# A change to a kernel

A Trainium2 kernel in raw Bass. Each change is traced through the code before it is run; then its result is given, and at the end why.

## The inputs

From the reference program:

~~~python
kernel_name = 'mk_cond_seq_d2_seqx_r8_97dd11'
~~~

The reference program's inputs, by name, type and shape:

~~~text
x: float32 [16, 128, 144]
cond_1152: float32 [16, 144]
L0_cond_W_qkv: float32 [144, 432]
L0_cond_b_qkv: float32 [432]
L0_cond_W_proj: float32 [144, 144]
L0_cond_b_proj: float32 [144]
L0_cond_W_fc1: float32 [144, 576]
L0_cond_b_fc1: float32 [576]
L0_cond_W_fc2: float32 [576, 144]
L0_cond_b_fc2: float32 [144]
L0_cond_W_ada: float32 [144, 864]
L0_cond_b_ada: float32 [864]
L1_cond_P: float32 [144, 64]
L1_cond_W: float32 [2016, 144]
L1_cond_b: float32 [2016]
~~~

## The kernel

This version passes the check below. Parts that the changes do not touch are left out, as marked.

~~~python
from contextlib import ExitStack
from math import factorial
import concourse.bass as bass
from concourse import mybir
ALU = mybir.AluOpType
ACT = mybir.ActivationFunctionType
AX = mybir.AxisListType
F32 = mybir.dt.float32
BF16 = mybir.dt.bfloat16
I32 = mybir.dt.int32
class Links:
    def __init__(self, eng, sem, apart=None):
        self.eng, self.sem, self.base, self.n, self.apart = eng, sem, 0, 0, apart
    def link(self, ins):
        self.n += 1
        ins.then_inc(self.sem, 1)
        wait(self.eng, self.sem, self.base + self.n, self.apart)
    def mark(self, ins):
        self.n += 1
        ins.then_inc(self.sem, 1)
        return self.n
    def need(self, mark):
        wait(self.eng, self.sem, self.base + mark, self.apart)
# ... lines 24 to 38 left out
def wait(eng, sem, value, apart=None):
    if isinstance(value, int) and value <= 0:
        return
    eng.wait_ge(sem, value)
    if apart is not None and not isinstance(value, int):
        eng.sem_inc(apart, 1)
def adaln_block_then_rotation(nc, x, cond, W_qkv, b_qkv, W_proj, b_proj, W_fc1, b_fc1, W_fc2, b_fc2,
                              W_ada, b_ada, P, W, bvec, gates_dram, out):
    B, L, C = x.shape
    H = 16
    D = C // H
    FF = W_fc1.shape[1]
    RD = P.shape[1]
# ... lines 52 to 57 left out
    NC = B // 2
    FK = FF // 128
    FR = FF - 128 * FK
    NQ = B // 4
# ... lines 62 to 64 left out
    VS, VO = 48, 16
# ... lines 66 to 70 left out
    with ExitStack() as ctx:
        def sb(name, shape, dt=F32):
            return ctx.enter_context(nc.sbuf_tensor(name, shape, dt))
        def sem(name):
            return ctx.enter_context(nc.semaphore(name))
        banks = ctx.enter_context(nc.psum_tensor("banks", [128, 8, 512], F32))
        bank = [banks[:, i, :] for i in range(8)]
        x_all = sb("x_all", [128, B, C])
# ... lines 79 to 92 left out
        halves = sb("halves", [128, 128])
        upper = sb("upper", [128, RD])
        negmask = sb("negmask", [128, RD])
# ... lines 96 to 102 stand in the diff
        sP1, sP2 = sb("sP1", [C1, 2, NC]), sb("sP2", [128, 2, NC])
        mod1, mod2 = sb("mod1", [C1, 4, B]), sb("mod2", [C2, 4, B])
        gates_sb = sb("gates_sb", [B, 2 * C])
# ... lines 106 to 112 stand in the diff
        kstk = sb("kstk", [128, H, SL])
# ... lines 114 to 131 left out
        M_all = sb("M_all", [128, B // 2, C])
        UT, UTr = sb("UT", [128, C]), sb("UTr", [RD, 4, 32])
        U1, U2m = sb("U1", [C1, RD]), sb("U2m", [128, 4, RD])
        group = sb("group", [128, 4])
# ... lines 136 to 146 stand in the diff
        Dm = sb("Dm", [128, NC, RD])
        Xm = sb("Xm", [128, NC, RD])
        Ym = sb("Ym", [128, NC, RD])
        N1, N2, N3 = sb("N1", [128, NC, RD]), sb("N2", [128, NC, RD]), sb("N3", [128, NC, RD])
        evenL, evenH = sb("evenL", [128, NC, RD]), sb("evenH", [128, NC, RD])
        oddL, oddH = sb("oddL", [128, NC, RD]), sb("oddH", [128, NC, RD])
        rowsq = sb("rowsq", [128, NC])
        fro = sb("fro", [128, NC])
# ... lines 155 to 159 left out
        s_ldc, s_lda, s_ldb, s_ldq, s_ldp, s_ldm, s_ldP = (
# ... lines 161 to 171 left out
        s_LP, s_L, s_LTp, s_rsq, s_frp, s_anyp, s_flag = (
            sem(n) for n in ("s_LP", "s_L", "s_LTp", "s_rsq", "s_frp", "s_anyp", "s_flag"))
        s_Bs, s_Np, s_N, s_ev, s_od, s_high, s_Y, s_X, s_Xp, s_xsp, s_xs, s_xd, s_R, s_Bm, s_fro = (
            sem(n) for n in ("s_Bs", "s_Np", "s_N", "s_ev", "s_od", "s_high", "s_Y", "s_X", "s_Xp", "s_xsp", "s_xs", "s_xd", "s_R", "s_Bm", "s_fro"))
        s_Gp, s_Z, s_var1, s_rstd1, s_var2, s_rstd2 = (
# ... lines 177 to 179 left out
            sem(n) for n in ("s_xn", "s_xnT", "s_hT", "s_qkv", "s_stk", "s_V", "s_kT", "s_KT", "s_qT", "s_QT", "s_S", "s_max",
                             "s_qmT", "s_qz", "s_QM", "s_ST", "s_E", "s_pv", "s_O", "s_Ot", "s_on", "s_OnT", "s_oT", "s_proj",
                             "s_pr", "s_x1", "s_st1"))
        s_zm, s_Grow, s_Gstep, s_root, s_Brow, s_Bstep = (
            sem(n) for n in ("s_zm", "s_Grow", "s_Gstep", "s_root", "s_Brow", "s_Bstep"))
        s_diag, s_dred, s_usc, s_ETp, s_ET, s_UTp, s_UT, s_Up, s_U, s_Mp, s_M = (
            sem(n) for n in ("s_diag", "s_dred", "s_usc", "s_ETp", "s_ET", "s_UTp", "s_UT", "s_Up", "s_U", "s_Mp", "s_M"))
# ... lines 187 to 193 stand in the diff
            return within(b, -2, B - 3)
        def prepares(b):
            return within(b, -1, B - 2)
        def scoring(b):
            return within(b, 0, B - 1)
        def weighing(b):
            return within(b, 1, B)
# ... lines 201 to 211 left out
        def only(b, step):
            return isinstance(b, int) and b == step
        ENTRIES, MATRIX, POWER, HALVES, ODD, SQUARE = 2, 5, 7, 10, 11, 12
        def power(b):
            return isinstance(b, int) and POWER <= b < POWER + 3
        def squaring(b):
            return isinstance(b, int) and SQUARE <= b < SQUARE + SQ
# ... lines 219 to 274 left out
        def _(pool):
            lk = Links(pool, o_pool, s_apart[0])
            link = lk.link
# ... lines 278 to 309 left out
            def inverse_roots(first, last, seen, n, done):
                wait(pool, seen, n, s_apart[0])
                var = mv[:, first:last, 1:2].rearrange("p b a -> p (b a)")
# ... lines 313 to 324 stand in the diff
                nc.gpsimd.tensor_tensor(zm[:, :], Z[:, k + 2 * RD:k + 2 * RD + 1], negmask[:, k:k + 1],
# ... lines 326 to 328 left out
                nc.gpsimd.memset(qstk[b % 2][:, :, D:D + 1], 0.0).then_inc(s_qz, 1)
# ... lines 330 to 345 stand in the diff
                        square_root(STEPS[b, q])
# ... lines 347 to 359 stand in the diff
                masked_column(k)
# ... lines 361 to 364 left out
            pool.wait_ge(s_ldm, 16 * (7 + 2 * FK))
# ... lines 366 to 374 left out
        def _(act):
            lk = Links(act, o_act)
            link = lk.link
# ... lines 378 to 386 left out
            def generator_weights(n):
                act.wait_ge(s_wTp, n + 1)
                nc.scalar.activation(wskT1[:, 504 * n:504 * n + 504], bank[2 * (n % 2)][:, 0:504], ACT.Copy).then_inc(s_wTd1, 1)
            def evacuated(M, bk, seen, n, done):
                act.wait_ge(seen, n)
                nc.scalar.activation(M[:, :, :].rearrange("p c n -> p (c n)"), bank[bk][:, :], ACT.Copy).then_inc(done, 1)
# ... lines 393 to 398 stand in the diff
                for t, m, n in ((hT1[:, :], mod1, C1), (hT2[0:C2, :], mod2, C2)):
                    nc.scalar.activation(t, bank[4][0:n, (0 if n == C1 else 128):(128 if n == C1 else 256)], ACT.Identity,
                                         bias=m[:, 0, b:b + 1], scale=m[:, 1, b:b + 1]).then_inc(s_hT, 1)
            def modulated_main(b):
                act.wait_ge(m_xnT, b - 1)
                wait(act, m_fc1, b // 4 - 1)
                nc.scalar.activation(hT1q[b // 4 % 2][:, 128 * (b % 4):128 * (b % 4) + 128], bank[7][:, 0:128], ACT.Identity,
                                     bias=mod1[:, 2, b:b + 1], scale=mod1[:, 3, b:b + 1]).then_inc(m_hT, 1)
# ... lines 407 to 418 left out
            def stacked(b):
# ... lines 420 to 425 left out
                nc.scalar.activation(kstk[:, :, 0:D], per_head(1), ACT.Copy).then_inc(s_stk, 1)
                wait(act, s_pv, 2 * b - 4)
                nc.scalar.activation(V[b % 3][:, :, VO:VO + D], per_head(2), ACT.Copy).then_inc(s_V, 1)
            def exponentials(b, g):
                act.wait_ge(s_ST, 2 * b + g + 1)
                wait(act, s_pv, 2 * b - 1 + g)
# ... lines 432 to 440 stand in the diff
                if prepares(b):
                    modulated(b + 1)
                if closing(b):
# ... lines 444 to 461 stand in the diff
                    evacuated(Xm, 5, s_Xp, b - SQUARE + 1, s_X)
                    evacuated(Ym, 4, s_Xp, b - SQUARE + 1, s_Y)
                if closing(b):
                    act.wait_ge(s_OnT, b - 1)
                    nc.scalar.activation(oT1[:, :], bank[5][:, 0:128], ACT.Copy).then_inc(s_oT, 1)
# ... lines 467 to 475 stand in the diff
            queries_copied(0)
# ... lines 477 to 492 left out
            def z_evacuated(Q):
                act.wait_ge(m_z, Q + 1)
                wait(act, m_rot, Q)
                nc.scalar.activation(zq[:, :], bank[2][:, 0:256], ACT.Copy).then_inc(m_zT, 1)
            for Q in range(NQ):
                for j in range(4):
                    if Q + 1 < NQ:
                        modulated_main(4 * Q + 4 + j)
                    if j == (1 if Q == 0 else 0):
# ... lines 502 to 507 stand in the diff
        @block.vector
        def _(dve):
            lk = Links(dve, o_dve)
            link = lk.link
            TT, TS, STT = nc.vector.tensor_tensor, nc.vector.tensor_scalar, nc.vector.scalar_tensor_tensor
            def flat(t):
                return t[:, :, :].rearrange("p c n -> p (c n)")
# ... lines 515 to 575 left out
            def triangles():
                dve.wait_ge(s_win, 16 * (RD - 1))
                TT(A0[:, :, :], A0[:, :, :], upper[:, :].rearrange("p (a n) -> p a n", a=1).to_broadcast([128, NC, RD]),
                   ALU.mult).then_inc(s_L, 1)
# ... lines 580 to 586 stand in the diff
                if part == 2:
                    nc.vector.tensor_reduce(rowsq[:, :], A0[:, :, :], AX.X, ALU.add).then_inc(s_rsq, 1)
            eye_c = eye2[:, :].rearrange("p (a n) -> p a n", a=1).to_broadcast([128, NC, RD])
            def scaled(part):
                def each(t):
# ... lines 592 to 598 stand in the diff
                if part == 1:
                    link(TT(over[:, :, :], over[:, :, :], each(halving), ALU.mult))
                    link(nc.vector.tensor_reduce(nsc[:, :], over[:, :, :], AX.X, ALU.add))
# ... lines 602 to 635 left out
            def halves_joined(part):
                dve.wait_ge(s_high, 1)
                dve.wait_ge(s_od, 4)
                if part == 0:
                    STT(flat(evenL), bank[5], even(3), flat(evenL), ALU.mult, ALU.add).then_inc(s_ev, 1)
                if part == 1:
                    STT(flat(oddL), bank[4], odd(3), flat(oddL), ALU.mult, ALU.add).then_inc(s_od, 1)
            def exponential(part):
# ... lines 644 to 652 stand in the diff
                    link(nc.vector.memset(rep[:, :, :], 0.0))
                    return
                nc.vector.tensor_copy(rep[:, :, 0:C2], ident[0:C2, 0:C2].rearrange("p (a n) -> p a n", a=1)
                                      .to_broadcast([C2, FK, C2])).then_inc(s_rep, 1)
                nc.vector.tensor_reduce(onerow[:, :], ident[:, C2:128:32], AX.X, ALU.add).then_inc(s_rep, 1)
# ... lines 658 to 670 left out
            def more_squarings_then_R():
# ... lines 672 to 675 left out
                with dve.If(more_squarings > 0):
                    with dve.Fori(0, XSQ) as i:
# ... lines 678 to 684 left out
                        for M, bk, T in ((Xm, 4, A0), (Ym, 5, Dm)):
                            TT(T[:, :, :], bank[bk][:, :].rearrange("p (c n) -> p c n", c=NC), tb, ALU.mult).then_inc(s_xd, 1)
                            TT(M[:, :, :], M[:, :, :], kb, ALU.mult).then_inc(s_xd, 1)
                        wait(dve, s_xd, 8 * i + 6)
                        TT(flat(Xm), flat(Xm), flat(A0), ALU.add).then_inc(s_xd, 1)
                        TT(flat(Ym), flat(Ym), flat(Dm), ALU.add).then_inc(s_xd, 1)
# ... lines 691 to 700 stand in the diff
                dve.wait_ge(s_rstd2, b // 4 + 1)
                TS(xnq[:, b % 4, :], x_all[:, b, 0:C1], mv[:, b, 0:1], rstd[:, b:b + 1],
                   ALU.subtract, ALU.mult).then_inc(m_xn, 1)
                TS(xrq[:, b % 4, :, 0:C2], x_all[:, b:b + 1, C1:C].to_broadcast([128, FK, C2]), mv[:, b, 0:1], rstd[:, b:b + 1],
                   ALU.subtract, ALU.mult).then_inc(m_xn, 1)
# ... lines 706 to 723 left out
            def eliminations(k):
                G, B = k < RD - 1, k > 0
                if B:
                    j, jp = bass.ds(k - 1, 1), bass.ds(k - 1 + 2 * RD, 1)
                    bkk = bank[7][:, jp]
                    dve.wait_ge(s_Brow, k)
# ... lines 730 to 755 stand in the diff
                dve.wait_ge(s_proj, b + 1)
                wait(dve, s_x1, b)
                TT(tmp[:, :], bank[6][:, 256:256 + C], gates[:, b, 0:C], ALU.mult).then_inc(s_pr, 1)
            def statistics(b):
                dve.wait_ge(s_x1, b + 1)
                nc.vector.bn_stats(stats[:, b, :], x_all[:, b, :]).then_inc(s_st1, 1)
# ... lines 762 to 768 left out
            def variances(first, last):
                dve.wait_ge(s_st1, last)
# ... lines 771 to 780 stand in the diff
            def scaled_UT():
                dve.wait_ge(s_UTp, 1)
                dve.wait_ge(s_usc, 1)
                TS(UT[:, :], bank[4][:, 0:C], usc[:, 0:1], None, ALU.mult).then_inc(s_UT, 1)
                TS(UTr[:, :, :], bank[4][0:RD, C - 32:C].rearrange("p (a n) -> p a n", a=1).to_broadcast([RD, 4, 32]),
                   usc[0:RD, 0:1], None, ALU.mult).then_inc(s_UT, 1)
            def U_copied():
                dve.wait_ge(s_Up, 1)
                nc.vector.tensor_copy(U1[:, :], bank[4][:, 0:RD]).then_inc(s_U, 1)
                for j in range(4):
                    TS(U2m[:, j, :], bank[4][:, RD:2 * RD], group[:, j:j + 1], None, ALU.mult).then_inc(s_U, 1)
# ... lines 792 to 797 left out
            def attention(b):
                for q in range(4):
                    if scoring(b) and q % 2 == 0:
                        maximum(b, q // 2)
                    if q == 2 and b == MATRIX:
# ... lines 803 to 810 stand in the diff
                    if (b, q) in STEPS:
                        eliminations(STEPS[b, q])
                    if q == 0 and b == B:
# ... lines 814 to 845 stand in the diff
                        modulated_rest(5)
# ... lines 847 to 880 left out
                        dve.wait_ge(s_gld, 16)
# ... lines 882 to 892 stand in the diff
            generator_weights(1)
# ... lines 894 to 910 left out
            def rotated_added(Q):
                dve.wait_ge(m_rot, Q + 1)
                for n in range(2):
                    two = x_all[:, 4 * Q + 2 * n:4 * Q + 2 * n + 2, :].rearrange("p b c -> p (b c)")
                    TT(two, two, bank[3 + n][:, 0:2 * C], ALU.add).then_inc(m_out, 1)
            for Q in range(NQ):
                if 1 <= Q < NQ - 1:
                    for j in range(4):
                        modulated_rest(4 * Q + 4 + j)
# ... lines 920 to 927 stand in the diff
            for j in range(4):
                x2_made(4 * NQ - 4 + j)
# ... lines 930 to 941 left out
        def _(pe):
            mm = nc.tensor.matmul
# ... lines 944 to 978 left out
            def gate_rows():
                pe.wait_ge(s_mod, 8)
                for n, col in enumerate((2, 5)):
                    dst = bank[3][0:B, 128 + C * n:128 + C * n + C]
# ... lines 983 to 985 left out
            def generator_entries(n):
                dst = bank[5 - n % 2][0:B, 0:504]
# ... lines 988 to 993 left out
            def product(bk, lhs, rhs):
                for c in range(NC):
                    for own, cols in both(c):
                        ins = mm(bank[bk][own, cols], lhs[own, c, :], rhs[own, c, :], start=True, stop=True)
                return ins
            def matrices_T(M, bk, done):
                for c in range(NC):
                    for own, cols in both(c):
                        ins = mm(bank[bk][own, cols], M[own, c, :], eye2[own, :], start=True, stop=True)
                ins.then_inc(done, 1)
# ... lines 1004 to 1010 left out
            def high_halves(b):
# ... lines 1012 to 1014 left out
                pe.wait_ge(s_KT, b + 2)
                pe.wait_ge(s_QT, b + 2)
                product(4, N3, oddH)
                product(5, N3, evenH).then_inc(s_high, 1)
# ... lines 1019 to 1026 stand in the diff
                pe.wait_ge(s_KT, min(b + 2, B))
                pe.wait_ge(s_QT, min(b + 2, B))
                product(5, Ym, Xm)
# ... lines 1030 to 1037 stand in the diff
                pe.wait_ge(s_rep, 1)
                pe.wait_ge(s_mod, 4)
                mm(bank[4][:, 32:32 + 2 * B], rep[:, :, :].rearrange("p a n -> p (a n)"),
                   mod2[:, 2:4, :].rearrange("p k b -> p (k b)"), start=True, stop=True).then_inc(s_repP, 1)
                mm(bank[4][0:32, NC:2 * NC], ones[:, :], over[:, :, 0], start=True, stop=True).then_inc(s_anyp, 1)
            def generator_stage(b):
                if 0 <= b < ENTRIES:
                    pe.wait_ge(s_ldb, 16)
                    pe.wait_ge(s_KT, b + 2)
                    generator_entries(2 * b)
                    pe.wait_ge(s_QT, b + 2)
# ... lines 1049 to 1056 stand in the diff
                    any_and_replicas(b)
                if power(b):
# ... lines 1059 to 1063 left out
                if squaring(b):
                    squared(b)
            def bank5_read(b):
# ... lines 1067 to 1089 stand in the diff
                if b == HALVES:
                    pe.wait_ge(s_od, 5)
                if squaring(b):
                    pe.wait_ge(s_Y, b - SQUARE + 2)
# ... lines 1094 to 1154 left out
            def scores_T(b, g):
                pe.wait_ge(s_QM, b + 1)
                pe.wait_ge(s_max, min(2 * b + 3 + g, 2 * B))
                wait(pe, s_E, 2 * b + g)
                for j in range(2):
                    for r in range(4):
                        rows = slice(32 * r, 32 * r + 32)
                        ins = mm(bank[r][:, 128 * j:128 * j + 128], KT[b % 3][rows, 2 * g + j, :], QM[rows, 2 * g + j, :],
                                 start=True, stop=True)
                ins.then_inc(s_ST, 1)
            def values(b, g):
# ... lines 1166 to 1172 left out
                for p in range(2):
                    for i in range(4):
                        own, cols = slice(32 * i, 32 * i + 32), slice(128 * g, 128 * g + 128)
                        first = VS * (8 * g + 2 * i + p) + (0 if p else VO)
# ... lines 1177 to 1194 left out
            def step(b, q, before=None):
                if before == heads_back:
                    rows_read(max([-1] + [n for at, n in STEPS.items() if at < (b, q)]) + 1)
                    before(b - 2)
                if (b, q) in STEPS:
                    if closing(b) and q > 1:
                        pe.wait_ge(s_on, b - 1)
                    step_rows(STEPS[b, q])
                if before == projection:
                    before(b - 2)
# ... lines 1205 to 1207 left out
            def step_rows(k):
# ... lines 1209 to 1213 left out
                if k > 0:
                    cols = slice(2 * RD + k - 1, 3 * RD)
                    mm(bank[7][:, cols], ident[:, k - 1:k].to_broadcast([128, 128]), Z[:, cols],
                       start=True, stop=True).then_inc(s_Brow, 1)
            def more_squarings():
# ... lines 1219 to 1228 stand in the diff
                        for c in range(NC):
                            for own, cols in both(c):
# ... lines 1231 to 1246 stand in the diff
            def attention(b):
                if scoring(b):
                    scores(b, 0)
                step(b, 0)
# ... lines 1251 to 1265 stand in the diff
                if b == B:
                    first_rest_T()
                if scoring(b):
# ... lines 1269 to 1291 stand in the diff
                    else:
# ... lines 1293 to 1314 left out
            pe.wait_ge(s_QT, 1)
            inputs_T(1)
            generator_weights(1)
# ... lines 1318 to 1338 stand in the diff
                       start=True, stop=False)
                for n in range(2):
                    ins = mm(bank[4][FR * n:FR * n + FR, 0:256], wfc1b[:, :], hT2q[Q % 2][:, 256 * n:256 * n + 256],
                             start=False, stop=True)
# ... lines 1343 to 1350 stand in the diff
                    rows = slice(32 * k, 32 * k + K2)
                    ins = mm(bank[k][:, :], wfc1r[rows, :], hT2q[Q % 2][rows, :], start=False, stop=True)
                ins.then_inc(m_fc1, 1)
            def fc2(b):
# ... lines 1355 to 1358 left out
                dst = bank[5 + b % 2][:, 0:C]
# ... lines 1360 to 1365 left out
            def x2_T(Q):
# ... lines 1367 to 1371 left out
                for j in range(4):
                    pe.transpose(bank[0][:, 128 * j:128 * j + 128], x_all[:, 4 * Q + j, 0:C1], ident[:, :])
                pe.transpose(bank[1][:, 0:128], x2r[:, Q, :, :].rearrange("p a n -> p (a n)"), ident[:, :]).then_inc(m_x2T, 1)
            def projected(Q):
                pe.wait_ge(m_xT, Q + 1)
                pe.wait_ge(m_xT2, Q + 1)
                wait(pe, m_zT, Q)
                for n in range(2):
                    mm(bank[2][64 * n:64 * n + 64, 0:256], U1[:, :], xT1q[:, 256 * n:256 * n + 256], start=True, stop=False)
                for j in (0, 2, 1, 3):
                    ins = mm(bank[2][64 * (j // 2):64 * (j // 2) + 64, 128 * (j % 2):128 * (j % 2) + 128],
                             U2m[:, j, :], xT2q[:, :], start=False, stop=(j % 2 == 1))
                ins.then_inc(m_z, 1)
# ... lines 1385 to 1396 stand in the diff
            fc1_last(0)
# ... lines 1398 to 1400 left out
            for Q in range(1, NQ):
                fc1_last(Q)
                for k in range(FK):
                    fc1_main(Q, k)
# ... lines 1405 to 1414 stand in the diff
            x2_T(1)
            fc2(4 * NQ - 2)
# ... lines 1417 to 1442 left out
    B, L, C = inputs["x"].shape
# ... lines 1444 to 1448 left out
~~~

## The check

Each version is built for the chip and then run in the instruction-level simulator with its race detector on. The run must end, and the outputs must be finite and agree with the reference within bounds. A version can fail by a data race, a semaphore race, a deadlock, NaN or inf, wrong values, a read of memory that it has not written, or a refusal by the build. The simulator fills memory that was never written with NaN and refuses most reads of bytes that still belong to an earlier tile.

## Change 1, to the kernel above

~~~diff
--- before.py
+++ after.py
@@ -96,7 +96,7 @@
         zeros = sb("zeros", [128, 128])
         eye8 = sb("eye8", [128, 8, RD])
         mhalf = sb("mhalf", [128, B])
-        mtwo = sb("mtwo", [128, 1])
+        mtwo, scrap = sb("mtwo", [128, 1]), sb("scrap", [128, 1])
         sil = sb("sil", [B, C])
         sexp = sb("sexp", [B, C])
         sT1, sT2 = sb("sT1", [C1, B]), sb("sT2", [128, B])
@@ -106,7 +106,7 @@
         gates = sb("gates", [128, B, 2 * C])
         stats = sb("stats", [128, B, 6])
         mv = sb("mv", [128, B, 2])
-        rstd = sb("rstd", [128, B])
+        rstd, shift = sb("rstd", [128, B]), sb("shift", [128, B])
         xn = sb("xn", [128, C])
         hT1, hT2 = sb("hT1", [C1, 128]), sb("hT2", [128, 128])
         qstk = [sb(f"qstk{p}", [128, H, SL]) for p in range(2)]
@@ -136,11 +136,11 @@
         ET = sb("ET", [RD, 2, RD])
         PT = sb("PT", [RD, C])
         Z = sb("Z", [128, 3 * RD])
-        rec = sb("rec", [128, RD])
+        rec = sb("rec", [128, RD, 2])
         root, nroot2 = sb("root", [128, RD]), sb("nroot2", [128, RD])
         zm = sb("zm", [128, 1])
         cG = sb("cG", [128, RD])
-        cB, c, w = sb("cB", [128, 1]), sb("c", [128, 1]), sb("w", [128, 1])
+        cB, c = sb("cB", [128, 1]), sb("c", [128, 1])
         dG, dB, usc = sb("dG", [128, RD]), sb("dB", [128, RD]), sb("usc", [128, 4])
         v = sb("v", [B, NSK + 1])
         A0, Bm = sb("A0", [128, NC, RD]), sb("Bm", [128, NC, RD])
@@ -187,7 +187,7 @@
         (m_xn, m_xnT, m_hT, m_h2, m_f4, m_fc1, m_gT, m_fc2, m_tmp, m_x2, m_x2r, m_x2T, m_xT, m_xT2, m_z, m_zT, m_rot, m_out, m_gb, m_x1b) = (
             sem(n) for n in ("m_xn", "m_xnT", "m_hT", "m_h2", "m_f4", "m_fc1", "m_gT", "m_fc2", "m_tmp", "m_x2", "m_x2r", "m_x2T",
                              "m_xT", "m_xT2", "m_z", "m_zT", "m_rot", "m_out", "m_gb", "m_x1b"))
-        s_rep, s_repP, s_mod2r = (sem(n) for n in ("s_rep", "s_repP", "s_mod2r"))
+        s_rep, s_repP, s_mod2r, s_table = (sem(n) for n in ("s_rep", "s_repP", "s_mod2r", "s_table"))
         def within(b, first, last):
             return not isinstance(b, int) or first <= b <= last
         def normalizing(b):
@@ -313,12 +313,18 @@
                 link(nc.gpsimd.tensor_scalar(rstd[:, first:last], var, EPS, None, ALU.add))
                 nc.gpsimd.tensor_tensor(rstd[:, first:last], rstd[:, first:last], mhalf[:, first:last],
                                         ALU.pow).then_inc(done, 1)
+            def shifts(first, last):
+                pool.wait_ge(s_rstd1, first // 2 + 1)
+                mean = mv[:, first:last, 0:1].rearrange("p b a -> p (b a)")
+                link(nc.gpsimd.tensor_tensor(shift[:, first:last], mean, rstd[:, first:last], ALU.mult))
+                nc.gpsimd.tensor_scalar(shift[:, first:last], shift[:, first:last], -1.0, None, ALU.mult).then_inc(s_rstd1, 1)
             pool.wait_ge(k_fill, 3)
             inverse_roots(0, 4, s_var1, 1, s_rstd1)
+            shifts(0, 4)
             def square_root(k):
                 wait(pool, s_Gstep, k + 1)
                 at = slice(k, k + 1)
-                link(nc.gpsimd.tensor_tensor(root[:, at], rec[:, at], mhalf[:, 0:1], ALU.pow))
+                link(nc.gpsimd.tensor_tensor(root[:, at], rec[:, k, 0:1], mhalf[:, 0:1], ALU.pow))
                 nc.gpsimd.tensor_tensor(nroot2[:, at], root[:, at], mtwo[:, :], ALU.mult).then_inc(s_root, 1)
             def masked_column(k):
                 wait(pool, s_Bstep, k)
@@ -330,16 +336,19 @@
             def added(b):
                 pool.wait_ge(s_pr, b + 1)
                 nc.gpsimd.tensor_tensor(x_all[:, b, :], x_all[:, b, :], tmp[:, :], ALU.add).then_inc(s_x1, 1)
-            def scales_of_U():
+            def diagonals():
                 pool.wait_ge(s_Bstep, RD - 1)
                 nc.gpsimd.tensor_tensor(dG[:, :], Z[:, 0:RD], eye2[:, :], ALU.mult).then_inc(s_diag, 1)
                 nc.gpsimd.tensor_tensor(dB[:, :], Z[:, 2 * RD:3 * RD], eye2[:, :], ALU.mult).then_inc(s_diag, 1)
+            def scales_of_U():
                 pool.wait_ge(s_dred, 2)
                 link(nc.gpsimd.tensor_tensor(usc[:, 2:3], usc[:, 0:1], mhalf[:, 0:1], ALU.pow))
                 link(nc.gpsimd.tensor_scalar(usc[:, 3:4], usc[:, 1:2], 0.0, -2.0, ALU.is_ge, ALU.mult))
                 nc.gpsimd.tensor_scalar(usc[:, 0:1], usc[:, 3:4], 1.0, usc[:, 2:3], ALU.add, ALU.mult).then_inc(s_usc, 1)
             def attention(b):
                 for q in range(4):
+                    if q == 0 and b == B:
+                        diagonals()
                     if q == 0 and within(b, 3, B + 1):
                         added(b - 3)
                     if STEPS.get((b, q), RD) < RD - 1:
@@ -347,13 +356,14 @@
                         masked_column(STEPS[b, q])
                     if q == 3 and b in (1, 5, 9):
                         inverse_roots(b + 3, b + 7, s_var1, b + 2, s_rstd1)
+                        shifts(b + 3, b + 7)
                     if q == 1 and b in (8, 12, 16):
                         inverse_roots(b - 8, b - 4, s_var2, b // 4 - 1, s_rstd2)
                     if q == 0 and within(b, 1, B - 2):
                         column_cleared(b - 1)
                     if q == 3 and b == B + 1:
                         added(B - 1)
-                    if q == 1 and b == B:
+                    if q == 3 and b == B:
                         scales_of_U()
             for k in range(FIRST):
                 square_root(k)
@@ -393,6 +403,11 @@
             def generator_entries(n):
                 act.wait_ge(s_vP, n + 1)
                 nc.scalar.activation(v[:, 1 + 504 * n:505 + 504 * n], bank[5 - n % 2][0:B, 0:504], ACT.Copy).then_inc(s_v, 1)
+            def normalized(b):
+                wait(act, s_xnT, b)
+                act.wait_ge(s_rstd1, 2 * (b // 4) + 2)
+                nc.scalar.activation(xn[:, :], x_all[:, b, :], ACT.Identity, bias=shift[:, b:b + 1],
+                                     scale=rstd[:, b:b + 1]).then_inc(s_xn, 1)
             def modulated(b):
                 act.wait_ge(s_xnT, b + 1)
                 wait(act, s_qkv, b)
@@ -432,9 +447,12 @@
                 nc.scalar.activation(E[:, g, :, :, :].rearrange("p r j t -> p r (j t)"), scored(g), ACT.Exp).then_inc(s_E, 1)
             def products_copied():
                 act.wait_ge(s_Mp, 1)
-                for n in range(4):
-                    nc.scalar.activation(M_all[:, 2 * n:2 * n + 2, :].rearrange("p s c -> p (s c)"), bank[n][:, 0:2 * C],
-                                         ACT.Copy).then_inc(s_M, 1)
+                for p in range(2):
+                    nc.scalar.activation(M_all[:, NQ * p:NQ * p + NQ - 1, :].rearrange("p s c -> p (s c)"),
+                                         bank[(7, 4)[p]][:, 0:(NQ - 1) * C], ACT.Copy).then_inc(s_M, 1)
+                act.wait_ge(s_Mp, 2)
+                for p in range(2):
+                    nc.scalar.activation(M_all[:, NQ * p + NQ - 1, :], bank[3][:, C * p:C * p + C], ACT.Copy).then_inc(s_M, 1)
             def attention(b):
                 if weighing(b):
                     queries_again(b - 1)
@@ -444,18 +462,20 @@
                     act.wait_ge(s_pv, 2 * b - 2)
                     wait(act, s_Ot, b - 2)
                     nc.scalar.activation(Osb[:, :], bank[6][:, 0:256], ACT.Copy).then_inc(s_O, 1)
+                if b == B + 1:
+                    nc.scalar.activation(scrap[:, :], mtwo[:, :], ACT.Gelu_apprx_tanh).then_inc(s_table, 1)
                 if prepares(b):
                     stacked(b + 1)
                 if weighing(b):
                     exponentials(b - 1, 0)
-                if only(b, B + 1):
-                    products_copied()
                 if prepares(b):
                     keys_copied(b + 1)
                     queries_copied(b + 1)
                 if 0 <= b < ENTRIES:
                     generator_entries(2 * b)
                     generator_entries(2 * b + 1)
+                if normalizing(b):
+                    normalized(b + 2)
                 if power(b):
                     evacuated((N1, N2, N3)[b - POWER], 5, s_Np, b - POWER + 1, s_N)
                 if squaring(b):
@@ -467,9 +487,11 @@
                     nc.scalar.activation(oT2[0:C2, :], bank[5][0:C2, 128:256], ACT.Copy).then_inc(s_oT, 1)
                 if weighing(b):
                     exponentials(b - 1, 1)
+            normalized(0)
             act.wait_ge(s_mod, 4)
             act.wait_ge(k_pool, 1)
             modulated(0)
+            normalized(1)
             act.wait_ge(k_stack, N_STACK)
             stacked(0)
             keys_copied(0)
@@ -502,6 +524,7 @@
                         gelu(Q, FK)
                 for k in range(FK):
                     gelu(Q, k)
+            products_copied()
             for Q in range(NQ):
                 x2T_evacuated(Q)
                 z_evacuated(Q)
@@ -580,7 +603,7 @@
             def generator(part):
                 if part == 0:
                     dve.wait_ge(s_LTp, 1)
-                    TT(flat(Bm), bank[5], flat(A0), ALU.subtract).then_inc(s_Bm, 1)
+                    TT(flat(Bm), bank[4], flat(A0), ALU.subtract).then_inc(s_Bm, 1)
                 if part == 1:
                     dve.wait_ge(s_Bm, 1)
                     link(TT(flat(A0), flat(Bm), flat(Bm), ALU.mult))
@@ -592,7 +615,7 @@
                     return t[:, :].rearrange("p (a i) -> p a i", a=1).to_broadcast([128, NC, XSQ])
                 if part == 0:
                     dve.wait_ge(s_frp, 1)
-                    nc.vector.tensor_copy(fro[:, :], bank[5][:, 0:NC]).then_inc(s_fro, 1)
+                    nc.vector.tensor_copy(fro[:, :], bank[4][:, 0:NC]).then_inc(s_fro, 1)
                     dve.wait_ge(s_fro, 1)
                     link(TT(over[:, :, :], fro[:, :].rearrange("p (c a) -> p c a", a=1).to_broadcast([128, NC, XSQ]),
                             each(limit), ALU.is_gt))
@@ -644,9 +667,9 @@
                 dve.wait_ge(s_high, 2)
                 dve.wait_ge(s_ev, 6)
                 if part == 0:
-                    TT(flat(Ym), flat(evenL), bank[5], ALU.add).then_inc(s_Y, 1)
+                    TT(flat(Ym), flat(evenL), bank[4], ALU.add).then_inc(s_Y, 1)
                 if part == 1:
-                    TT(flat(Xm), flat(evenL), bank[5], ALU.subtract).then_inc(s_X, 1)
+                    TT(flat(Xm), flat(evenL), bank[4], ALU.subtract).then_inc(s_X, 1)
             def replicas(part):
                 if part == 0:
                     lk.mark(nc.vector.memset(xrq[:, :, :, :], 0.0))
@@ -691,10 +714,6 @@
                         wait(dve, s_xd, 8 * i + 8)
                         dve.sem_inc(s_xs, 1)
                 TT(Xm[:, :, :], Xm[:, :, :], eye_c, ALU.subtract).then_inc(s_R, 1)
-            def normalized(b):
-                wait(dve, s_xnT, b)
-                dve.wait_ge(s_rstd1, b // 4 + 1)
-                TS(xn[:, :], x_all[:, b, :], mv[:, b, 0:1], rstd[:, b:b + 1], ALU.subtract, ALU.mult).then_inc(s_xn, 1)
             def normalized_again(b):
                 if b >= 4:
                     dve.wait_ge(m_xnT, max(2, b - 5))
@@ -730,26 +749,27 @@
                 if G:
                     kk = bass.ds(k, 1)
                     dve.wait_ge(s_Grow, k + 1)
-                    got_rec = lk.mark(nc.vector.reciprocal(rec[:, kk], bank[7][:, kk]))
                 if B:
+                    wait(dve, s_root, k)
+                    got_sign = lk.mark(TS(cB[:, :], bkk, 0.0, nroot2[:, j], ALU.is_ge, ALU.mult))
                     wait(dve, s_zm, k)
                     got_c = lk.mark(STT(c[:, :], bkk, cG[:, j], zm[:, :], ALU.mult, ALU.subtract))
-                    wait(dve, s_root, k)
-                    got_sign = lk.mark(TS(cB[:, :], bkk, 0.0, nroot2[:, j], ALU.is_ge, ALU.mult))
+                    lk.need(got_sign)
+                    link(STT(bank[7][:, 3 * RD:3 * RD + 1], cB[:, :], root[:, j], bkk, ALU.add, ALU.subtract))
+                first, last = (0 if G else 1), (2 if B else 1)
+                pivots = bank[7][:, k:3 * RD + 1:3 * RD - k][:, first:last]
+                got_rec = lk.mark(nc.vector.reciprocal(rec[:, k, first:last], pivots))
+                lk.need(got_rec)
                 if G:
-                    lk.need(got_rec)
-                    got_cG = lk.mark(TS(cG[:, kk], Z[:, kk], rec[:, kk], negmask[:, kk], ALU.mult, ALU.mult))
+                    got_cG = lk.mark(TS(cG[:, kk], Z[:, kk], rec[:, k, 0:1], negmask[:, kk], ALU.mult, ALU.mult))
                 if B:
-                    lk.need(got_sign)
-                    got_pivot = lk.mark(STT(w[:, :], cB[:, :], root[:, j], bkk, ALU.add, ALU.subtract))
+                    got_cB = lk.mark(STT(cB[:, :], c[:, :], rec[:, k, 1:2], cG[:, j], ALU.mult, ALU.add))
                 if G:
                     lk.need(got_cG)
                     cols = columns_left(k)[0]
                     STT(Z[:, cols], bank[7][:, cols], cG[:, kk], Z[:, cols], ALU.mult, ALU.add).then_inc(s_Gstep, 1)
                 if B:
-                    lk.need(got_pivot)
-                    link(nc.vector.reciprocal(w[:, :], w[:, :]))
-                    link(STT(cB[:, :], c[:, :], w[:, :], cG[:, j], ALU.mult, ALU.add))
+                    lk.need(got_cB)
                     cols = columns_left(k)[1]
                     STT(Z[:, cols], bank[7][:, cols], cB[:, :], Z[:, cols], ALU.mult, ALU.add).then_inc(s_Bstep, 1)
             def gated(b):
@@ -771,10 +791,11 @@
                 for b in range(first, last):
                     ins = nc.vector.bn_aggr(mv[:, b, :], stats[:, b, :])
                 ins.then_inc(s_var2, 1)
-            def transposed_E():
+            def sums_of_diagonals():
                 dve.wait_ge(s_diag, 2)
                 nc.vector.tensor_reduce(usc[:, 0:1], dG[:, :], AX.X, ALU.add).then_inc(s_dred, 1)
                 nc.vector.tensor_reduce(usc[:, 1:2], dB[:, :], AX.X, ALU.add).then_inc(s_dred, 1)
+            def transposed_E():
                 dve.wait_ge(s_ETp, 1)
                 for p in range(2):
                     nc.vector.tensor_copy(ET[:, p, :], bank[4][0:RD, 512 - RD:512]).then_inc(s_ET, 1)
@@ -803,8 +824,6 @@
                         generator(0)
                     if q == 2 and b == MATRIX + 1:
                         scaled(0)
-                    if q == 2 and b == HALVES:
-                        halves_joined(0)
                     if q == 2 and b == ODD:
                         exponential(0)
                         exponential(1)
@@ -814,32 +833,29 @@
                         first_modulated_main()
                     if q == 1 and within(b, 3, B + 1):
                         statistics(b - 3)
-                    if q == 1 and b == B + 1:
-                        U_copied()
                     if q == 1 and closing(b):
                         divided(b - 2)
                     if q == 1 and b == B:
                         first_modulated_rest()
-                        transposed_E()
                         normalized_again(4)
-                        normalized_again(5)
+                        sums_of_diagonals()
                     if q == 2 and b == B + 1:
                         normalized_again(6)
                     if q == 2 and b == POWER:
                         any_over(0)
                         any_over(1)
                     if q == 2 and b == HALVES:
+                        halves_joined(0)
                         halves_joined(1)
-                    if q == 2 and normalizing(b):
-                        normalized(b + 2)
                     if q == 3 and closing(b):
                         gated(b - 2)
-                    if q == 3 and b == B - 2:
-                        for j in range(4):
-                            normalized_again(j)
+                    if q == 3 and B - 4 <= b < B - 1:
+                        normalized_again(b - B + 4)
+                    if q == 1 and b == B - 2:
+                        normalized_again(3)
                     if q == 3 and b == B:
-                        scaled_UT()
                         more_squarings_then_R()
+                        normalized_again(5)
                     if q == 3 and b == B + 1:
                         normalized_again(7)
                         modulated_rest(4)
@@ -882,11 +898,9 @@
             moments(0, 4)
             modulations(0, bank[6])
             gram_copied()
-            normalized(0)
             modulations(1, bank[3])
             eliminations(0)
             gates_copied()
-            normalized(1)
             conditions_by_parity()
             generator_weights(0)
             eliminations(1)
@@ -920,8 +934,14 @@
                 if Q + 2 < NQ:
                     for j in range(2):
                         normalized_again(4 * Q + 8 + j)
+                if Q == 1:
+                    transposed_E()
+                if Q == 2:
+                    U_copied()
                 for j in range(4):
                     if Q >= 1:
+                        if Q == 1 and j == 2:
+                            scaled_UT()
                         x2_made(4 * Q - 4 + j)
                     if Q + 2 < NQ and j < 2:
                         normalized_again(4 * Q + 10 + j)
@@ -1019,8 +1039,8 @@
             def odd_part(b):
                 pe.wait_ge(s_od, 5)
                 pe.wait_ge(s_ev, 6)
-                pe.wait_ge(s_KT, b + 2)
-                product(5, Bm, oddL).then_inc(s_high, 1)
+                pe.wait_ge(s_QT, b + 2)
+                product(4, Bm, oddL).then_inc(s_high, 1)
             def squared(b):
                 pe.wait_ge(s_X, b - SQUARE + 1)
                 pe.wait_ge(s_Y, b - SQUARE + 1)
@@ -1030,8 +1050,8 @@
                 product(4, Xm, Ym).then_inc(s_Xp, 1)
             def norms(b):
                 pe.wait_ge(s_rsq, 1)
-                pe.wait_ge(s_KT, b + 2)
-                mm(bank[5][:, 0:NC], halves[:, :], rowsq[:, :], start=True, stop=True).then_inc(s_frp, 1)
+                pe.wait_ge(s_QT, b + 2)
+                mm(bank[4][:, 0:NC], halves[:, :], rowsq[:, :], start=True, stop=True).then_inc(s_frp, 1)
             def any_and_replicas(b):
                 pe.wait_ge(s_Bs, 1)
                 pe.wait_ge(s_QT, b + 2)
@@ -1049,8 +1069,8 @@
                     generator_entries(2 * b + 1)
                 if b == MATRIX:
                     pe.wait_ge(s_L, 1)
-                    pe.wait_ge(s_KT, b + 2)
-                    matrices_T(A0, 5, s_LTp)
+                    pe.wait_ge(s_QT, b + 2)
+                    matrices_T(A0, 4, s_LTp)
                 if b == MATRIX + 1:
                     norms(b)
                 if b == POWER:
@@ -1067,23 +1087,23 @@
                 wait(pe, s_KT, min(b + 2, B))
                 if 0 <= b < ENTRIES:
                     pe.wait_ge(s_v, 2 * b + 1)
-                if b == MATRIX:
-                    pe.wait_ge(s_Bm, 1)
-                if b == MATRIX + 1:
-                    pe.wait_ge(s_fro, 1)
                 if power(b):
                     pe.wait_ge(s_N, b - POWER + 1)
                 if b == HALVES:
                     pe.wait_ge(s_ev, 6)
-                if b == ODD:
-                    pe.wait_ge(s_X, 1)
-                    pe.wait_ge(s_Y, 1)
                 if squaring(b):
                     pe.wait_ge(s_X, b - SQUARE + 2)
             def bank4_read(b):
                 wait(pe, s_QT, min(b + 2, B))
                 if 0 <= b < ENTRIES:
                     pe.wait_ge(s_v, 2 * b + 2)
+                if b == MATRIX:
+                    pe.wait_ge(s_Bm, 1)
+                if b == MATRIX + 1:
+                    pe.wait_ge(s_fro, 1)
+                if b == ODD:
+                    pe.wait_ge(s_X, 1)
+                    pe.wait_ge(s_Y, 1)
                 if b == POWER:
                     pe.wait_ge(s_mod2r, 2)
                     pe.wait_ge(s_flag, 1)
@@ -1219,10 +1239,10 @@
                 pe.wait_ge(s_flag, 1)
                 pe.wait_ge(s_X, 1 + SQ)
                 pe.wait_ge(s_Y, 1 + SQ)
-                pe.wait_ge(s_UT, 2)
-                pe.wait_ge(s_oT, 2 * B - 2)
                 asked = pe.value_load(flag[0:1, 0:1])
                 with pe.If(asked > 0):
+                    pe.wait_ge(m_h2, 4)
+                    pe.wait_ge(s_oT, 2 * B - 2)
                     pe.sem_inc(s_xs, 1)
                     with pe.Fori(0, XSQ) as i:
                         wait(pe, s_xs, i + 1, s_apart[1])
@@ -1231,16 +1251,17 @@
                                 mm(bank[4][own, cols], Ym[own, c, :], Xm[own, c, :], start=True, stop=True)
                                 ins = mm(bank[5][own, cols], Xm[own, c, :], Ym[own, c, :], start=True, stop=True)
                         ins.then_inc(s_xsp, 1)
-            def U_parts(b, part):
+            def U_parts(part):
                 if part == 0:
-                    pe.wait_ge(s_Bstep, RD - 1)
-                    pe.wait_ge(m_h2, 4)
+                    pe.wait_ge(s_Gstep, RD - 1)
+                    pe.wait_ge(m_gT, 6)
                     pe.transpose(bank[4][0:RD, 512 - RD:512], Z[0:RD, RD:2 * RD], ident[0:RD, 0:RD]).then_inc(s_ETp, 1)
                 if part == 1:
                     pe.wait_ge(s_ET, 2)
                     mm(bank[4][:, 0:C], twice(ET[:, :, :]), PT[:, :], start=True, stop=True).then_inc(s_UTp, 1)
                 if part == 2:
                     pe.wait_ge(s_UT, 2)
+                    pe.wait_ge(m_gT, 11)
                     pe.transpose(bank[4][:, 0:RD], UT[0:RD, 0:C1], ident[0:RD, 0:RD])
                     pe.transpose(bank[4][:, RD:2 * RD], UTr[:, :, :].rearrange("p a n -> p (a n)"),
                                  ident[0:RD, 0:RD]).then_inc(s_Up, 1)
@@ -1251,15 +1272,16 @@
                 if closing(b):
                     values(b - 2, 1)
                 if b == B + 1:
-                    products()
+                    pe.wait_ge(s_ldm, 16 * (7 + 2 * FK))
+                    pe.wait_ge(s_E, 2 * B)
+                    fc1_main(0, 0)
                 if prepares(b):
                     qkv(b + 1)
                 if weighing(b):
                     scores_T(b - 1, 0)
                 step(b, 1, heads_back if closing(b) else None)
                 if b == B + 1:
-                    pe.wait_ge(s_ldm, 16 * (7 + 2 * FK))
-                    fc1_main(0, 0)
+                    fc1_main(0, 1)
                 if prepares(b):
                     keys_T(b + 1)
                     queries_T(b + 1)
@@ -1269,23 +1291,24 @@
                     scores(b, 1)
                 if weighing(b):
                     values(b - 1, 0)
+                third_first = within(b, 0, ENTRIES - 1) or b == HALVES or squaring(b)
+                if third_first:
+                    step(b, 2)
                 generator_stage(b)
-                if b == B:
-                    U_parts(b, 0)
-                step(b, 2)
+                if not third_first:
+                    step(b, 2)
+                if weighing(b) and third_first:
+                    scores_T(b - 1, 1)
                 if closing(b):
                     bank5_read(b)
                     normalized_T(b - 2)
                 if b == B + 1:
-                    fc1_main(0, 1)
-                if weighing(b):
+                    fc1_main(0, 2)
+                if weighing(b) and not third_first:
                     scores_T(b - 1, 1)
-                if b == B:
-                    U_parts(b, 1)
                 step(b, 3, projection if closing(b) else None)
                 if b == B:
                     more_squarings()
-                    U_parts(b, 2)
                 if scoring(b):
                     if closing(b):
                         pe.wait_ge(s_oT, 2 * b - 2)
@@ -1318,21 +1341,27 @@
             generator_weights(2)
             step_rows(2)
             generator_weights(3)
-            def products():
-                pe.wait_ge(s_R, 1)
-                pe.wait_ge(s_UT, 2)
-                pe.wait_ge(s_E, 2 * B)
-                for c in range(NC):
+            def products(n):
+                if n == 0:
+                    pe.wait_ge(s_R, 1)
+                    pe.wait_ge(s_UT, 2)
+                    pe.wait_ge(m_hT, B)
+                    pe.wait_ge(m_gT, 5 * NQ - 4)
+                else:
+                    pe.wait_ge(m_gT, 5 * NQ)
+                for c in (range(NC - 2) if n == 0 else range(NC - 2, NC)):
                     for p in range(2):
                         own, half, Q = slice(64 * p, 64 * p + 64), slice(64 * (c % 2), 64 * (c % 2) + 64), c // 2
-                        ins = mm(bank[2 * p + Q // 2][half, C * (Q % 2):C * (Q % 2) + C], Xm[own, c, :], UT[own, :],
-                                 start=True, stop=True)
+                        dst = bank[(7, 4)[p]][half, C * Q:C * Q + C] if n == 0 else bank[3][half, C * p:C * p + C]
+                        ins = mm(dst, Xm[own, c, :], UT[own, :], start=True, stop=True)
                 ins.then_inc(s_Mp, 1)
             def fc1_last(Q):
                 pe.wait_ge(m_hT, 4 * Q + 4)
                 pe.wait_ge(m_h2, 4 * Q + 4)
                 wait(pe, m_gT, 5 * Q - 4)
-                if Q == 0:
+                if Q == 2:
+                    pe.wait_ge(s_UT, 2)
+                if Q == 3:
                     pe.wait_ge(s_U, 5)
                 for n in range(2):
                     mm(bank[4][FR * n:FR * n + FR, 0:256], wfc1a[:, 128 * FK:FF], hT1q[Q % 2][:, 256 * n:256 * n + 256],
@@ -1343,8 +1372,6 @@
                 ins.then_inc(m_f4, 1)
             def fc1_main(Q, k):
                 wait(pe, m_gT, 5 * Q - 3 + k)
-                if Q == 0:
-                    pe.wait_ge(s_M, k + 1)
                 mm(bank[k][:, :], wfc1a[:, 128 * k:128 * k + 128], hT1q[Q % 2][:, :], start=True, stop=False)
             def fc1_rest(Q):
                 for k in range(FK):
@@ -1385,12 +1412,12 @@
             def rotated(Q):
                 pe.wait_ge(m_zT, Q + 1)
                 wait(pe, m_out, 2 * Q)
+                pe.wait_ge(s_M, 4)
                 for j in (0, 2, 1, 3):
                     own, side = slice(64 * (j // 2), 64 * (j // 2) + 64), j % 2
                     ins = mm(bank[3 + j // 2][:, C * side:C * side + C], zq[own, 128 * side:128 * side + 128],
                              M_all[own, NQ * side + Q, :], start=True, stop=True)
                 ins.then_inc(m_rot, 1)
-            fc1_main(0, 2)
             transposed_again(4)
             fc1_main(0, 3)
             transposed_again(5)
@@ -1405,10 +1432,19 @@
                     if Q + 1 < NQ:
                         transposed_again(4 * Q + 4 + k)
                 fc1_rest(Q)
+                if Q == 1:
+                    U_parts(0)
+                if Q == 2:
+                    U_parts(2)
                 if Q >= 1:
                     for j in range(4):
                         fc2(4 * Q - 4 + j)
+                        if Q == 1 and j == 1:
+                            U_parts(1)
+                        if Q == NQ - 1 and j == 0:
+                            products(0)
             fc2(4 * NQ - 4)
+            products(1)
             x2_T(0)
             fc2(4 * NQ - 3)
             projected(0)
~~~

### Trace

1. The diff, in order.
   - New `scrap` and `shift`. `rec` becomes [128, RD, 2], and `w` goes. New `s_table`.
   - Pool gains `shifts` (second `s_rstd1` increment per group). `square_root` reads `rec[:, k, 0:1]`. `diagonals` is split from `scales_of_U`.
   - ACT gains `normalized`, a Gelu on `scrap`, and `products_copied` after the gelus.
   - The LTp, norm and odd products move from bank 5 to bank 4, with their waits.
   - `eliminations` writes bank 7 column 3*RD and takes one reciprocal.
   - `normalized_again`, `transposed_E`, `scaled_UT` and `U_copied` move.
   - PE: the `third_first` order, `U_parts` and `products(n)` late, `s_M` waited in `rotated`.

2. Sizes. `flat(Bm)` against a bank gives NC*RD = 512. With B = 16 (`m_gT` arithmetic and M_all slots agree), NC = 8, RD = 64, NQ = 4. Three products per bank need 3*C ≤ 512 columns; `bank[n][:, 0:2 * C]` and the C2-wide replicas agree with C near 144. The small new tiles need no sum.

3. Does `s_rstd1` still count right? `shifts(first, ...)` waits `first // 2 + 1`: 1, 3, 5, 7 for first = 0, 4, 8, 12, each the value after that group's `inverse_roots`. ACT waits `2 * (b // 4) + 2`: 2, 4, 6, 8. The printed former reader on DVE is removed. It closes.

4. ACT `normalized(b + 2)` overwrites `xn`. It waits `s_xnT` b+2, which `modulated(b + 1)` already waited for earlier in the same pass, so no new blocking. First trips: `normalized(0)`, `modulated(0)` waits s_xnT 1, then `normalized(1)`. Last: b = 13 gives 15. `x_all[:, b]` is overwritten by Pool only after `s_pr`, which descends from this `xn`. Bias -mean*rstd and scale rstd equal the old formula.

5. Eliminations. k = 0: first:last = 0:1, column 0. k = 30: slice 30:193:162 names columns 30 and 192. k = 63: 63:193:129, then 1:2, is column 192. The STT that writes column 192 has SBUF inputs and one PSUM input, in fp32, and is linked before the reciprocal. B rows end at column 191. PE's `s_Grow` and `s_Brow` are both waited first. `root[:, j]` has `s_root` k, and Pool's `square_root(k-1)` needs only `s_Gstep` k. `c` is covered by `got_rec`, a later count on the same semaphore. The overwrite of `cB` in the next step follows `s_Brow`. Lines 1209 to 1213, which hold back the next PE rows, are left out.

6. Generator banks. At MATRIX, MATRIX+1 and ODD, PE waits `s_QT` b+2 before writing bank 4, and `bank4_read` now waits `s_Bm`, `s_fro`, `s_X` and `s_Y`. All three DVE readers name bank 4.

7. `third_first`: at HALVES, PE does `step(b, 2)` before the products, and DVE now calls `halves_joined` after `eliminations`. At MATRIX and ODD, DVE reads before eliminating and PE's generator stage comes first. `scores_T(b-1, 1)` needs s_max 2b+2, given at the start of DVE q = 2. No cycle appears.

8. Can `diagonals` at (B, 0) deadlock? It waits s_Bstep 63 ahead of any square root in that slot. STEPS is left out. With three or so steps done up front, the remaining 61 fit the 64 slots before b = 16, but the deciding line is unseen.

9. `normalized_again(3)` at (14, 1) precedes (2) at (14, 3). The first transposes' `m_xn` wait is left out; a single wait for all eight counts would be indifferent to the order.

10. fc1_main(0, 0) lost `s_M` and the earlier `m_h2` wait. `s_E` 2B frees banks 0 to 3. `hT1q` was made at DVE (B, 0), ahead of `divided(B-2)`; PE met `s_on` in `normalized_T` before this. The optional squarings read banks 4 and 5 under `s_xd` waits before DVE's later `divided(B-1)`, so the next PE write to bank 5 is ordered too.

11. U parts. U_parts(0) waits m_gT 6, which is gelu(1, FK), the bank 4 reader. Part 1 waits s_ET 2. fc1_last(2) waits s_UT 2. Part 2 waits m_gT 11, and fc1_last(3) waits s_U 5. DVE reaches `scaled_UT` after x2_made(1), which needs fc2(1); PE issues U_parts(1) right after fc2(1). No cycle. `s_Gstep` 63 matches k = 0..62.

12. products(0) waits m_hT 16 and m_gT 16; fc1_last(3) has waited m_h2 16, so banks 7 and 4 are read out. products(1) waits m_gT 20 for bank 3. `s_M` gets four increments, matching `rotated`, and the slots NQ*p + Q match as well.

13. Do row tiles clash in products(1)? c = 6: p = 0 uses rows 0:64 into bank 3 partitions 0:64, columns 0:C; p = 1 uses rows 64:128 into the same partitions of bank 3, columns C:2C. The PSUM page of the Trainium skill says writes from different row tiles of one tiling mode into one bank and quadrant raise a collision on the chip. The old code and products(0) part p by bank. The bytes are disjoint, all on PE, and that page also has matmuls land in issue order, so no byte is raced. Whether the simulator models a PE-to-PE bank conflict is not shown; this stays a real hardware hazard and an open risk for the check.

14. The Gelu on `scrap` reads `mtwo`, filled long before and used by every `square_root`; nobody reads `scrap`. `usc` is final under `s_usc`.

15. Weighing. No fault is certain on the printed waits. The riskiest new access is the pair of row tiles writing bank 3 in products(1); its readers are ordered by m_gT 20 and s_Mp 2, and its columns are disjoint. Next come the unseen STEPS and m_xn waits. The forecast leans narrowly to a pass, with a bank conflict as the likeliest failure.

Verdict before the run: it passes the check (chance of passing: 60 in 100).

### Result

The version failed with a data race.

~~~text
PsumBankConflict: PSUM bank conflict (core 0): PE WRITE(banks) and the earlier PE WRITE(banks) both use PSUM bank 3, partitions 0-31, and nothing orders them: the earlier instruction is PE instruction #1718 and engine PE is only synchronized with PE instructions through #1707. PSUM collision: two Tensor Engine matmuls from different row tiles (stationary operands at SBUF partitions 0 and 64, tiling mode 64x64) write the same PSUM bank quadrant (partitions 0-63 and 0-63) without ordering. The PE array runs different row tiles of one tiling mode concurrently; on trn2 this is NRT error 1004 (PSUM_COLLISION) at 4 or more fp32 columns per matmul and silently wrong sums at 1-2 columns.
Prior Instruction I-6122 :  PE Matmult wait:S[m_gT]>=20 out=[dt.float32@banks_set+1536:[[4096, 64], [1, 144]]] in=[dt.float32@UT_set:[[144, 64], [1, 144]], dt.float32@Xm_set+384:[[512, 64], [1, 64]]] start_tensor_calc=True stop_tensor_calc=True tile_size=(64, 64) tile_position=(0, 0) 
Current Instruction I-6123 :  PE Matmult out=[dt.float32@banks_set+1680:[[4096, 64], [1, 144]]] in=[dt.float32@UT_set+9216:[[144, 64], [1, 144]], dt.float32@Xm_set+33152:[[512, 64], [1, 64]]] start_tensor_calc=True stop_tensor_calc=True tile_size=(64, 64) tile_position=(64, 0) 
~~~

## Trying a fix

Step 13 found this. I-6122 and I-6123 are products(1) at c = 6, p = 0 and 1: offsets 1536 and 1680 are bank 3, columns 0 and 144, from row tiles 0 and 64. Parting p over banks 3 and 2 separates them; projected must then await s_M before reusing bank 2.

~~~diff
--- before.py
+++ after.py
@@ -453,5 +453,5 @@
                 act.wait_ge(s_Mp, 2)
                 for p in range(2):
-                    nc.scalar.activation(M_all[:, NQ * p + NQ - 1, :], bank[3][:, C * p:C * p + C], ACT.Copy).then_inc(s_M, 1)
+                    nc.scalar.activation(M_all[:, NQ * p + NQ - 1, :], bank[3 - p][:, 0:C], ACT.Copy).then_inc(s_M, 1)
             def attention(b):
                 if weighing(b):
@@ -1353,5 +1353,5 @@
                     for p in range(2):
                         own, half, Q = slice(64 * p, 64 * p + 64), slice(64 * (c % 2), 64 * (c % 2) + 64), c // 2
-                        dst = bank[(7, 4)[p]][half, C * Q:C * Q + C] if n == 0 else bank[3][half, C * p:C * p + C]
+                        dst = bank[(7, 4)[p]][half, C * Q:C * Q + C] if n == 0 else bank[3 - p][half, 0:C]
                         ins = mm(dst, Xm[own, c, :], UT[own, :], start=True, stop=True)
                 ins.then_inc(s_Mp, 1)
@@ -1401,4 +1401,5 @@
                 pe.transpose(bank[1][:, 0:128], x2r[:, Q, :, :].rearrange("p a n -> p (a n)"), ident[:, :]).then_inc(m_x2T, 1)
             def projected(Q):
+                pe.wait_ge(s_M, 4)
                 pe.wait_ge(m_xT, Q + 1)
                 pe.wait_ge(m_xT2, Q + 1)
~~~

Each row tile now has its own bank, and m_gT 20 covers the last gelu reads of banks 2 and 3. The s_M 4 wait orders projected(0) after the copy out of bank 2; ACT needs only s_Mp 2, issued earlier on PE, so no cycle arises. Counts and allocated space stay unchanged. The remaining risk is a fault hidden behind this one, in the left-out tail lines or the numerical result. Chance of passing: 87 in 100.

The patched version passed the check.

The run confirms that parting `p` over banks 3 and 2 cures the collision; the patched version was not run on a chip. The cause says that `projected` "must then await s_M": no run tested that hunk alone, and the left-out increments of `m_xT` and `m_xT2` may already give the order. With the new wait, the one in `rotated` is redundant. Nothing of the change is undone.

## Why change 1 failed

The Trainium skill's PSUM page decides the case: different row tiles may not write one bank and quadrant at the same time, so disjoint columns and queue order do not help. Before the change, `bank[2 * p + Q // 2]` kept the two values of `p` in different banks. A chip is harmed: the page measured error 1004 for such writes at four or more fp32 columns, and here each matmul writes 144.

The trace in hindsight. Step 13 found the exact pair, cited the right rule and rightly called it a real hardware hazard, but then weakened it for the check: "all on PE, and that page also has matmuls land in issue order, so no byte is raced." Issue order and disjoint bytes do not answer a bank collision. The step left open whether the simulator models such a conflict; the result shows that it does, and counts it as a data race.

Step 15 then named this pair the riskiest access and a bank conflict the likeliest failure, but leaned to a pass and set m_gT 20, s_Mp 2 and disjoint columns against the risk. The two waits order PE against ACT, and none of the three separates the two writes. "No fault is certain on the printed waits" was therefore false: no wait stands between these adjacent matmuls on any schedule. The patched version adds none there either; it takes away the shared bank.

To carry over. When matmul outputs are packed into fewer PSUM banks, list for each bank and quadrant the start partition and the tiling mode of every stationary operand written there. Two different row tiles of one tiling mode with nothing ordering them are a collision, whatever the columns and although both are on the Tensor Engine queue.
